# A change to a kernel

A Trainium2 kernel in raw Bass. Each change is traced through the code before it is run; then its result is given, and at the end why.

## The inputs

From the reference program:

~~~python
kernel_name = 'mk_gnn_resnorm_d4_gnn_r8_7e25ef'
~~~

The reference program's inputs, by name, type and shape:

~~~text
x: float32 [6250, 64]
src: int32 [206250]
dst: int32 [206250]
edge_attr_32: float32 [206250, 32]
edge_weight: float32 [206250]
edge_weight_n2: float32 [206250]
L0_gnn_W_low: float32 [64, 64]
L0_gnn_W_high: float32 [64, 64]
L0_gnn_W_mlp: float32 [64, 64]
L0_gnn_av_low: float32 [64, 1]
L0_gnn_av_high: float32 [64, 1]
L0_gnn_av_mlp: float32 [64, 1]
L0_gnn_att_vec: float32 [3, 3]
L1_gnn_u: float32 [16, 1]
L1_gnn_W1: float32 [97, 128]
L1_gnn_b1: float32 [128]
L1_gnn_W2: float32 [128, 64]
L1_gnn_b2: float32 [64]
L2_gnn_g: float32 [64, 256]
L2_gnn_mu: float32 [4, 2]
L2_gnn_sigma: float32 [4, 2]
L2_gnn_root: float32 [64, 64]
L2_gnn_bias: float32 [64]
L3_gnn_W1: float32 [64, 160]
L3_gnn_b1: float32 [64]
L3_gnn_W2: float32 [64, 64]
L3_gnn_b2: float32 [64]
L3_gnn_w_ih: float32 [192, 64]
L3_gnn_w_hh: float32 [192, 64]
L3_gnn_b_ih: float32 [192]
L3_gnn_b_hh: float32 [192]
~~~

## The kernel

This version passes the check below. Parts that the changes do not touch are left out, as marked.

~~~python
import concourse.bass as bass
from concourse import mybir
from contextlib import ExitStack
P = 128
CB = 32
BE = P * CB
SC = 10
SR = P * SC
NR = 4
SUB = 7
D = 64
F = 32
RW = F + 4
AT_DST, AT_LOW, AT_HIGH, AT_SRC = F, F + 1, F + 2, F + 3
HID = 128
W = 128
# ... lines 17 to 35 left out
    z.n, z.e, z.NBK, z.EP = n, e, blocks, blocks * BE
    z.NT, z.NP, z.NB = tiles, tiles * P, tiles // TB
# ... lines 38 to 46 left out
def at(g, size=1):
    return bass.ds(g * size, size)
# ... lines 49 to 64 left out
    def sb(name, shape, dt=fp32):
        return ctx.enter_context(nc.sbuf_tensor(name, shape, dt))
    def ps(name, shape, dt=fp32):
        return ctx.enter_context(nc.psum_tensor(name, shape, dt))
    def sem(name):
        return nc.alloc_semaphore(name)
    return sb, ps, sem
def setup(nc, z, k, a):
    NBK = z.NBK
    with ExitStack() as ctx:
        sb, ps, sem = make(nc, ctx)
# ... lines 76 to 103 left out
        x_in = sem("x_in")
# ... lines 105 to 118 left out
            def _(act):
                act.dma_start(src_g[:, :], a["src_rows"].rearrange("(g e) -> g e", g=NBK)).then_inc(rows_loaded, 16)
                act.dma_start(dst_i[:, :], a["dst_pc"]).then_inc(dst_loaded, 16)
                act.wait_ge(lo_ready, 1)
                act.dma_start(a["lo_d"], lo_b[:, :]).then_inc(lo_out, 16)
                act.wait_ge(lo_out, 16)
# ... lines 125 to 196 left out
def placing(nc, z, k, a):
    NT, NBK, HC = z.NT, z.NBK, CB // 2
    BK = 8
    with ExitStack() as ctx:
        sb, ps, sem = make(nc, ctx)
        row = [sb(f"row{j}", [P, CB, RW]) for j in range(3)]
# ... lines 203 to 216 left out
        grid = [sb(f"grid{j}", [P, NT, RW]) for j in range(3)]
        dst_f = sb("dst_f", [P, NT])
        drel = [sb(f"drel{j}", [P, NT]) for j in range(3)]
# ... lines 220 to 233 left out
        row_in = [sem(f"row_in{j}") for j in range(3)]
        rows_out = [sem(f"rows_out{j}") for j in range(3)]
        lo_in = sem("lo_in")
        grid_in = [sem(f"grid_in{j}") for j in range(3)]
# ... lines 238 to 241 left out
            sem(n) for n in ("hot_ready", "lo_hot_ready", "cum_ready", "upto_ready", "found_ready", "found_read",
                             "sec_ready", "tot_ready", "place_ready", "val_ready", "hot16_ready", "sub_done", "grid_used",
                             "drel_ready", "deg_ready", "ones16_set", "placing_starts"))
        NS = NT // SUB
        gv = a["pay_d"][0:z.grid_rows, :].rearrange("(b l s) w -> b l (s w)", l=P, s=NT)
# ... lines 247 to 253 left out
        with nc.Block() as block:
            @block.sync
            def _(sp):
                def load_grid(b, i, j):
                    sp.wait_ge(rows_out[j], i * (CB * 16) + CB * 16)
                    sp.sem_inc(starts, 1)
                    sp.wait_ge(grid_used, b + 1)
                    sp.sem_inc(starts, 1)
                    sp.dma_start(grid[j][:, :, :].rearrange("p s w -> p (s w)"),
                                 gv[at(b)].rearrange("b l w -> (b l) w")).then_inc(grid_in[j], 16)
# ... lines 264 to 279 left out
            def _(pool):
                def stage(b, i, j):
                    pool.wait_ge(filled[j], i * 32 + 32)
                    pool.wait_ge(row_in[j], i * 16 + 16)
                    pool.wait_ge(place_ready, b + 1)
                    pool.sem_inc(k.pool_steps, 1)
                    for c in range(CB):
                        pool.indirect_dma_start(a["pay_d"][:, :], bass.IndirectOffsetOnAxis(ap=place[j][:, c:c + 1], axis=0),
                                                row[j][:, c, :], None).then_inc(rows_out[j], 16)
                over_thirds(pool, NBK, stage)
            @block.scalar
            def _(act):
                sc = nc.scalar
                def keep(b, i, j):
                    act.wait_ge(drel_ready, b + 1)
                    act.dma_start(a["drel_d"][at(b)].rearrange("b p s -> (b p) s"), drel[j][:, :]).then_inc(drel_out[j], 16)
                    act.wait_ge(deg_ready, b + 1)
                    act.dma_start(a["deg_w_d"][at(b), :], deg_w[j][:, :]).then_inc(deg_out[j], 16)
                def mark(b, i, j):
                    for u in range(NS):
                        act.wait_ge(val_ready, b * NS + (u + 1))
                        sc.activation(hot16[u % 2][:, :], onehot[u % 2][:, :, :].rearrange("p s w -> p (s w)"),
                                      ACT.Copy).then_inc(hot16_ready, 1)
# ... lines 303 to 318 left out
            def _(pe):
                mm = nc.tensor.matmul
# ... lines 321 to 373 left out
            def _(dve):
# ... lines 375 to 392 left out
                def ranks(b):
                    for h in range(2):
                        part = slice(h * HC, (h + 1) * HC)
# ... lines 396 to 491 left out
def over_rounds(eng, z, k, body):
    thirds = z.NBK // 3
    rounds = n_rounds(eng, k)
# ... lines 495 to 502 left out
def over_triples(eng, z, k, prepare, finish):
    thirds = z.NBK // 3
    rounds = n_rounds(eng, k)
# ... lines 506 to 514 left out
def n_rounds(eng, k):
    return eng.value_load(k.counts_i[0:1, 0:1], min_val=1, max_val=NR)
# ... lines 517 to 522 left out
def layer0_rest(nc, z, k, a):
    NBK = z.NBK
    with ExitStack() as ctx:
        sb, ps, sem = make(nc, ctx)
        row = [sb(f"r0_row{j}", [P, SC, RW]) for j in range(3)]
# ... lines 528 to 546 left out
        row_in = [sem(f"r0_row_in{j}") for j in range(3)]
        x_in = [sem(f"r0_x_in{j}") for j in range(3)]
# ... lines 549 to 551 left out
        with nc.Block() as block:
            @block.sync
            def _(sp):
                sp.dma_start(deg_w[:, :], a["deg_w_d"].rearrange("(a g) w -> a (g w)", a=1)).then_inc(deg_in, 16)
                def body(n, m, b, j, r):
                    sp.wait_ge(free, n + 1)
                    sp.sem_inc(k.sync_steps, 1)
                    sp.dma_start(row[j][:, :, :].rearrange("p c w -> p (c w)"),
                                 sv[bass.ds(b * NR + r, 1)].rearrange("k p w -> (k p) w")).then_inc(row_in[j], 16)
                    sp.dma_start(zv[at(b)], a["none"]).then_inc(cleared, 16)
                    sp.dma_start(dv[at(b)], a["far"]).then_inc(cleared, 16)
                over_rounds(sp, z, k, body)
                sp.dma_start(a["drel_d"][NR * NBK].rearrange("p s -> (p s)"), a["far"][0, 0:P * z.NT]).then_inc(cleared, 16)
                rounds = n_rounds(sp, k)
# ... lines 566 to 571 left out
            def _(pool):
                def body(n, m, b, j, r):
                    pool.wait_ge(row_in[j], m * 16 + 16)
                    pool.sem_inc(k.pool_steps, 1)
                    for c in range(SC):
                        pool.indirect_dma_start(xs[j][:, c, :], None, a["x"][:, :],
                                                bass.IndirectOffsetOnAxis(ap=row[j][:, c, AT_SRC:AT_SRC + 1].bitcast(i32), axis=0)
                                                ).then_inc(x_in[j], 16)
                over_rounds(pool, z, k, body)
            @block.scalar
            def _(act):
                count = n_windows(act, k)
                def body(n, m, b, j, r):
                    before = windows_before(act, z, k, m)
                    with act.Fori(0, count) as w:
                        act.wait_ge(onehot_ready[j], before + m + w + 1)
                        nc.scalar.activation(hot16[j][:, :], onehot[j][:, :, :].rearrange("p c w -> p (c w)"),
                                             ACT.Copy).then_inc(hot16_ready[j], 1)
                over_rounds(act, z, k, body)
            @block.tensor
            def _(pe):
                mm = nc.tensor.matmul
# ... lines 594 to 685 left out
def layer0_nodes(nc, z, k, a):
    with ExitStack() as ctx:
        sb, ps, sem = make(nc, ctx)
# ... lines 689 to 705 left out
        consts_in, x_in, staged, mm, relu, feats, sig, logit, expd, eps_in, eps_out, done = (
# ... lines 707 to 811 left out
        sb, ps, sem = make(nc, ctx)
# ... lines 813 to 822 left out
    NT = z.NT
    with ExitStack() as ctx:
        sb, ps, sem = make(nc, ctx)
# ... lines 826 to 836 left out
            def _(pe):
                nc.tensor.matmul(below[:, :], k.after[:, :], k.cnt_sec[:, :], start=True, stop=True).then_inc(sums, 1)
                nc.tensor.matmul(total[:, :], k.ones[:, :], k.cnt_sec[:, :], start=True, stop=True).then_inc(sums, 1)
            @block.gpsimd
            def _(pool):
                pool.iota(steps_i[:, :], pattern=[[4096, z.pairs]], base=3 * 2048, channel_multiplier=0).then_inc(iotas, 1)
                pool.iota(trash_i[:, :], pattern=[[P, 3 * SC]], base=z.SR4, channel_multiplier=1).then_inc(iotas, 1)
# ... lines 844 to 874 left out
def layer1_scatter(nc, z, k, a):
    NT = z.NT
    with ExitStack() as ctx:
        sb, ps, sem = make(nc, ctx)
        row = [sb(f"s_row{j}", [P, SC, RW]) for j in range(3)]
        place = [sb(f"s_place{j}", [P, SC], i32) for j in range(3)]
        nothing = sb("s_nothing", [P, 4 * RW])
# ... lines 882 to 889 left out
        ident_b = sb("s_ident_b", [P, P], bf16)
# ... lines 891 to 897 left out
        turned = ps("s_turned", [P, 2, 1024], bf16)
        cum = ps("s_cum", [P, 512])
        found = ps("s_found", [P, 512])
        row_in = [sem(f"s_row_in{j}") for j in range(3)]
# ... lines 902 to 908 left out
        with nc.Block() as block:
# ... lines 910 to 921 left out
                def body(n, m, b, j, r):
                    sp.wait_ge(rows_out[j], m * (SC * 16) + 16)
                    sp.sem_inc(k.sync_steps, 1)
                    sp.dma_start(row[j][:, :, :].rearrange("p c w -> p (c w)"),
                                 sv[bass.ds(b * NR + r, 1)].rearrange("k p w -> (k p) w")).then_inc(row_in[j], 16)
                over_rounds(sp, z, k, body)
            @block.gpsimd
            def _(pool):
# ... lines 930 to 936 left out
                def body(n, m, b, j, r):
                    pool.wait_ge(place_ready, n + 1)
                    pool.sem_inc(k.pool_steps, 1)
                    for c in range(SC):
                        pool.indirect_dma_start(a["sorted_d"][:, :], bass.IndirectOffsetOnAxis(ap=place[j][:, c:c + 1], axis=0),
                                                row[j][:, c, :], None).then_inc(rows_out[j], 16)
                over_rounds(pool, z, k, body)
                rounds = pool.value_load(k.counts_i[0:1, 0:1], min_val=1, max_val=NR)
# ... lines 945 to 948 left out
            def _(act):
                sc = nc.scalar
                def body(n, m, b, j, r):
                    act.wait_ge(keys_ready, n + 1)
                    sc.activation(keys[:, :, :], key[:, :].unsqueeze(2).to_broadcast([P, SC, P]), ACT.Copy).then_inc(bc_in, 1)
                    act.wait_ge(turned_ready, n + 1)
                    sc.activation(lo_hot[:, 0:8 * P], turned[:, 0, :], ACT.Copy).then_inc(lo_hot_ready, 1)
                    sc.activation(lo_hot[:, 8 * P:SC * P], turned[:, 1, 0:2 * P], ACT.Copy).then_inc(lo_hot_ready, 1)
                over_rounds(act, z, k, body)
            @block.tensor
            def _(pe):
                mm = nc.tensor.matmul
# ... lines 961 to 1033 left out
def layer1_scan(nc, z, k, a):
    TU = 4
    S = TU * P
    with ExitStack() as ctx:
        sb, ps, sem = make(nc, ctx)
# ... lines 1039 to 1052 left out
        laid, key_laid, turned, keys_ready, same_ready, cut_ready, scanned, back_ready, st_ready, starts = (
            sem(n) for n in ("laid_out", "key_laid_out", "turned", "keys_ready", "same_ready", "cut_ready", "scanned", "back_ready", "st_ready", "store_starts"))
        with nc.Block() as block:
            @block.sync
            def _(sp):
                pairs = scan_pairs(sp, z, k)
                def step(j, b):
                    wait(sp, laid, j - 1)
                    wait(sp, key_laid, j - 1)
                    sp.sem_inc(starts, 1)
                    for q in range(4):
                        sp.dma_start(ld[b][:, q, :], quarter(a["sorted_d"], z, pairs, q, j)).then_inc(ld_in[b], 16)
                over_pairs(sp, pairs, step)
# ... lines 1066 to 1146 left out
            def _(dve):
                v = nc.vector
                def step(j, b):
# ... lines 1150 to 1153 left out
                    first = isinstance(j, int) and j == 0
# ... lines 1155 to 1161 left out
def layer1_nodes(nc, z, k, a):
    Z = 3 * F + 2
    with ExitStack() as ctx:
        sb, ps, sem = make(nc, ctx)
# ... lines 1166 to 1190 left out
        with nc.Block() as block:
            @block.sync
            def _(sp):
                sp.dma_start(w1[0:Z - 1, :], a["L1_gnn_W1"]).then_inc(consts_in, 16)
                sp.dma_start(w1[Z - 1:Z, :], a["L1_gnn_b1"].rearrange("(a h) -> a h", a=1)).then_inc(consts_in, 16)
                sp.dma_start(w2[:, :], a["L1_gnn_W2"]).then_inc(consts_in, 16)
                sp.dma_start(b2[:, :], a["L1_gnn_b2"].rearrange("(a h) -> a h", a=1).to_broadcast([P, D])).then_inc(consts_in, 16)
                sp.dma_start(u[:, :], a["L1_gnn_u"][0:1, :].to_broadcast([P, 1])).then_inc(consts_in, 16)
                pairs = scan_pairs(sp, z, k)
                for q in range(3):
                    sp.dma_start(edge[:, q, :], quarter(a["scan_d"], z, pairs, q + 1, -1)[P - 1:P, 3 * 2 * F:4 * 2 * F]
                                 .to_broadcast([P, 2 * F])).then_inc(edge_in, 16)
            @block.gpsimd
            def _(pool):
                for t in range(z.NT):
                    pool.indirect_dma_start(ends[:, t, :], None, a["scan_d"][:, :],
                                            bass.IndirectOffsetOnAxis(ap=k.end_i[:, t:t + 1], axis=0)).then_inc(ends_in, 16)
            @block.vector
            def _(dve):
# ... lines 1210 to 1228 left out
                def features(b):
# ... lines 1230 to 1233 left out
                    for q in range(4):
                        part = ends[:, at(b, TB), :] if q == 3 else edge[:, q, :].unsqueeze(1).to_broadcast([P, TB, 2 * F])
# ... lines 1236 to 1294 left out
        sb, ps, sem = make(nc, ctx)
# ... lines 1296 to 1304 left out
def layer2_tables(nc, z, k, a):
    with ExitStack() as ctx:
        sb, ps, sem = make(nc, ctx)
# ... lines 1308 to 1319 left out
        with nc.Block() as block:
            @block.sync
            def _(sp):
                sp.dma_start(mu[:, :, :], a["L2_gnn_mu"].unsqueeze(0).to_broadcast([P, 4, 2])).then_inc(consts_in, 16)
                sp.dma_start(sigma[:, :, :], a["L2_gnn_sigma"].unsqueeze(0).to_broadcast([P, 4, 2])).then_inc(consts_in, 16)
                sp.wait_ge(xg_ready, 2)
                sp.dma_start(a["xg_d"].rearrange("(t p) w -> p t w", p=P), xg[:, :, :]).then_inc(xg_out, 16)
                sp.wait_ge(xg_out, 16)
            @block.gpsimd
            def _(pool):
                pool.tensor_copy(xg[:, :, 0:D], k.x[:, :].rearrange("p (t d) -> p t d", d=D)).then_inc(xg_ready, 1)
            @block.scalar
            def _(act):
# ... lines 1333 to 1336 left out
                def keep(b, s):
                    source = left[b % 2] if s else scaled[b % 2][:, :, :, :].rearrange("p t k d -> p (t k d)")
                    nc.scalar.activation(k.y[s][:, b * TB:(b + 1) * TB, :].rearrange("p t w -> p (t w)"), source[:, :],
                                         ACT.Copy).then_inc(part_ready, 1)
# ... lines 1341 to 1348 left out
            def _(dve):
# ... lines 1350 to 1382 left out
                def rest(b, s, source):
                    part = k.y[s][:, b * TB:(b + 1) * TB, :].rearrange("p t w -> p (t w)")
                    dve.wait_ge(part_ready, 3 * b + s + 1)
                    v.tensor_tensor(left[b % 2][:, :], source, part, ALU.subtract).then_inc(left_ready, 1)
# ... lines 1387 to 1394 left out
def layer2_edges(nc, z, k, a):
    NBK, NT = z.NBK, z.NT
    NS = NT // SUB
    with ExitStack() as ctx:
        sb, ps, sem = make(nc, ctx)
        row = [sb(f"g_row{j}", [P, SC, RW]) for j in range(3)]
        xs = [sb(f"g_x{j}", [P, SC, D + 4]) for j in range(3)]
        drel = [sb(f"g_drel{j}", [P, NT]) for j in range(3)]
        val = sb("g_val", [P, SC, 4, D])
        hot = [sb(f"g_hot{u}", [P, SUB, W], bf16) for u in range(NS)]
# ... lines 1405 to 1409 left out
        win_s = ps("g_win_s", [P, 2, 512])
        row_in = [sem(f"g_row_in{j}") for j in range(3)]
        drel_in = [sem(f"g_drel_in{j}") for j in range(3)]
# ... lines 1413 to 1418 stand in the diff
            def _(sp):
                def load_drel(n, j):
                    sp.dma_start(drel[j][:, :], a["drel_d"][at(n)].rearrange("n p s -> (n p) s")).then_inc(drel_in[j], 16)
                def body(n, m, b, j, r):
                    sp.wait_ge(free, n + 1)
                    sp.sem_inc(k.sync_steps, 1)
                    load_drel(n, j)
                    sp.dma_start(row[j][:, :, :].rearrange("p c w -> p (c w)"),
                                 sv[bass.ds(b * NR + r, 1)].rearrange("k p w -> (k p) w")).then_inc(row_in[j], 16)
                over_rounds(sp, z, k, body)
                rounds = n_rounds(sp, k)
                sp.wait_ge(free, rounds * NBK + 1)
                sp.sem_inc(k.sync_steps, 1)
                load_drel(rounds * NBK, 0)
            @block.gpsimd
            def _(pool):
                def body(n, m, b, j, r):
                    pool.wait_ge(row_in[j], m * 16 + 16)
                    pool.sem_inc(k.pool_steps, 1)
                    for c in range(SC):
# ... lines 1439 to 1441 left out
                        pool.indirect_dma_start(xs[j][:, c, :], None, a["xg_d"][:, :],
                                                bass.IndirectOffsetOnAxis(ap=row[j][:, c, AT_SRC:AT_SRC + 1].bitcast(i32), axis=0)
                                                ).then_inc(x_in[j], 16)
                over_rounds(pool, z, k, body)
            @block.tensor
            def _(pe):
                mm = nc.tensor.matmul
                count = n_windows(pe, k)
                def body(n, m, b, j, r):
                    before = windows_before(pe, z, k, n)
                    pe.wait_ge(fast_read, n + 1)
                    for u in range(NS):
                        pe.wait_ge(hot_ready, n * NS + (u + 1))
                        for s in range(SUB):
                            t = u * SUB + s
                            for h in range(2):
                                for q in range(3):
# ... lines 1459 to 1464 stand in the diff
                        for c in range(SC):
                            for h in range(2):
                                last = mm(win_s[:, h, 0:WS], val[:, c, 2 * h:2 * h + 2, :].rearrange("p k d -> p (k d)"),
# ... lines 1468 to 1473 stand in the diff
                dve.sem_inc(free, 3)
                dve.sem_inc(fast_read, 1)
                dve.sem_inc(hot_used, NS)
                def hots(n, m, j):
                    dve.wait_ge(drel_in[j], m * 16 + 16)
                    for u in range(NS):
                        dve.wait_ge(hot_used, n * NS + (u + 1))
                        v.tensor_tensor(hot[u][:, :, :], k.iota[:, :].unsqueeze(1).to_broadcast([P, SUB, W]),
                                        drel[j][:, u * SUB:(u + 1) * SUB].unsqueeze(2).to_broadcast([P, SUB, W]),
                                        ALU.is_equal).then_inc(hot_ready, 1)
# ... lines 1484 to 1487 left out
                def second(n, m, b, j):
                    dve.wait_ge(row_in[j], m * 16 + 16)
# ... lines 1490 to 1493 left out
                    dve.wait_ge(x_in[j], m * (SC * 16) + SC * 16)
# ... lines 1495 to 1521 left out
def layer2_nodes(nc, z, k, a):
    with ExitStack() as ctx:
        sb, ps, sem = make(nc, ctx)
# ... lines 1525 to 1535 left out
        consts_in, staged, turned, xt_ready, mm, products_read, eps_in, eps_out, done = (
# ... lines 1537 to 1539 left out
        with nc.Block() as block:
            @block.sync
            def _(sp):
                gv = a["L2_gnn_g"].rearrange("i (h two d) -> two i h d", h=2, two=2)
                for two in range(2):
                    sp.dma_start(g_w[two * D:(two + 1) * D, :, :], gv[two]).then_inc(consts_in, 16)
                sp.dma_start(root_w[:, :], a["L2_gnn_root"]).then_inc(consts_in, 16)
                sp.dma_start(bias[:, :], a["L2_gnn_bias"].rearrange("(a h) -> a h", a=1).to_broadcast([P, D])).then_inc(consts_in, 16)
# ... lines 1548 to 1586 left out
            def _(dve):
                v = nc.vector
                dve.wait_ge(consts_in, 16 * 4)
                with dve.Fori(0, z.NB) as b:
                    dve.drain()
                    dve.wait_ge(mm, b + 1)
                    part = lambda kk: pb[:, kk, 0:TB * D].rearrange("p (t d) -> p t d", d=D)
# ... lines 1594 to 1612 left out
        sb, ps, sem = make(nc, ctx)
# ... lines 1614 to 1617 left out
def layer3_tables(nc, z, k, a):
    with ExitStack() as ctx:
        sb, ps, sem = make(nc, ctx)
# ... lines 1621 to 1629 left out
        consts_in, staged, turned, xt_ready, products, pq_ready, one_set, zero_out, pq_out = (
# ... lines 1631 to 1637 left out
        with nc.Block() as block:
# ... lines 1639 to 1659 left out
            def _(dve):
# ... lines 1661 to 1665 left out
                for b in range(z.NB):
                    part, q = parts[b % 2], k.pq[:, b * TB:(b + 1) * TB, D:2 * D]
# ... lines 1668 to 1677 left out
                    v.tensor_copy(part[:, :, 2, :], left[:, :, :]).then_inc(parts_ready, 1)
            @block.scalar
            def _(act):
                sc = nc.scalar
                for b in range(z.NB):
                    wait(act, turned, b)
                    sc.activation(xs[:, :], k.x[:, b * TB * D:(b + 1) * TB * D], ACT.Copy).then_inc(staged, 1)
                    act.wait_ge(turned, b + 1)
                    wait(act, products, b)
                    for h, (t0, t1_) in enumerate(halves):
                        sc.activation(xt[0:D, t0 * P:t1_ * P], xt_ps[:, h, 0:(t1_ - t0) * P], ACT.Copy).then_inc(xt_ready, 1)
                    act.wait_ge(products, b + 1)
                    for h, (t0, t1_) in enumerate(halves):
                        sc.activation(k.pq[:, b * TB + t0:b * TB + t1_, :],
                                      pq_ps[:, h, 0:(t1_ - t0) * P].rearrange("p (t d) -> p t d", d=P), ACT.Copy).then_inc(pq_ready, 1)
            @block.tensor
            def _(pe):
                pe.wait_ge(consts_in, 16 * 3)
                pe.wait_ge(one_set, 3)
                for b in range(z.NB):
# ... lines 1698 to 1702 left out
                    last.then_inc(turned, 1)
# ... lines 1704 to 1709 left out
def layer3_edges(nc, z, k, a):
    NBK, NT = z.NBK, z.NT
    NS = NT // SUB
    SA = 4
    SB = SUB - SA
    LAG = 3
# ... lines 1716 to 1731 stand in the diff
        parts = [sb(f"m_parts{u}", [P, SUB, 4 * D], bf16) for u in range(RING)]
# ... lines 1733 to 1751 stand in the diff
                             "m_pre_ready", "m_added", "m_hi_ready", "m_left_ready", "m_mid_ready", "m_lo_ready", "m_hid_used", "m_fast_ready", "m_turned_s", "m_copied_s",
                             "m_pre_s_ready", "m_added_s", "m_hid_s_ready", "m_onehot_ready", "m_win_ready", "m_kept", "m_row_kept"))
        sv = sec_view(z, a)
        gv = a["pay_d"][0:z.grid_rows, :].rearrange("(b l s) w -> b l (s w)", l=P, s=NT)
        with nc.Block() as block:
            @block.sync
            def _(sp):
                sp.wait_ge(consts_set, 1)
                for c in range(SA):
# ... lines 1761 to 1784 stand in the diff
                    pool.wait_ge(row_in[j], m * 16 + 16)
                    pool.sem_inc(k.pool_steps, 1)
                    for c in range(SC):
# ... lines 1788 to 1790 left out
                        pool.indirect_dma_start(ps_x[j][:, c, :], None, a["from_src_d"][:, :],
                                                bass.IndirectOffsetOnAxis(ap=row[j][:, c, AT_SRC:AT_SRC + 1].bitcast(i32), axis=0)
                                                ).then_inc(x_in[j], 16)
                        pool.indirect_dma_start(qs_x[j][:, c, :], None, a["from_dst_d"][:, :],
                                                bass.IndirectOffsetOnAxis(ap=row[j][:, c, AT_DST:AT_DST + 1].bitcast(i32), axis=0)
                                                ).then_inc(x_in[j], 16)
                over_rounds(pool, z, k, body)
            @block.tensor
            def _(pe):
                mm, turn = nc.tensor.matmul, nc.tensor.transpose
                count = n_windows(pe, k)
# ... lines 1802 to 1820 stand in the diff
                        mm(out[:, first * D:(first + size) * D], ea_t[u % 2][0:size * F, o:o + P], w_four[0:size * F, 0:size * D],
# ... lines 1822 to 1832 stand in the diff
                    for s in range(SUB):
                        end = u == NS - 1 and s == SUB - 1
                        def high():
                            return mm(win[:, :], parts[u % RING][:, s, 0:2 * D], hot[u][:, s, :], start=(u == 0 and s == 0), stop=end)
                        def low():
                            return mm(win[:, :], parts[u % RING][:, s, 2 * D:4 * D], hot[u][:, s, :], start=False, stop=False)
# ... lines 1839 to 1845 left out
                def turn_second(n, m, j):
                    pe.wait_ge(row_kept, n + 1)
                    pe.wait_ge(added_s, n + 1)
                    for t in range(3):
                        c = slice(t * SA, min((t + 1) * SA, SC))
                        size = (c.stop - c.start) * F
                        last = turn(pre_s[0:size, 0, t * P:(t + 1) * P], ea_row[:, t * SA * F:t * SA * F + size], k.ident[:, :])
                    last.then_inc(turned_s, 1)
                def before_relu_second(n):
                    pe.wait_ge(copied_s, n * 2 + 2)
                    pe.wait_ge(added_s, n + 1)
                    for t in range(3):
                        size = min((t + 1) * SA, SC) - t * SA
                        o = (t % 2) * SA * D
                        last = mm(pre_s[:, t // 2, o:o + size * D], ea_s[0:size * F, t * P:(t + 1) * P], w_four[0:size * F, 0:size * D],
                                  start=True, stop=True)
# ... lines 1862 to 1868 stand in the diff
                        if u + 1 < NS:
                            turn_in(n, j, u + 1)
                        before_relu(n, j, u)
# ... lines 1872 to 1877 left out
                    with pe.Fori(0, count) as w:
                        pe.wait_ge(hid_s_ready, n + 1)
                        pe.wait_ge(onehot_ready, before + n + w + 1)
                        for c in range(SC):
                            last = mm(win_s[:, :], hid_s[:, c * D:(c + 1) * D], onehot[:, c, :], start=(c == 0), stop=(c == SC - 1))
# ... lines 1883 to 1885 left out
                over_rounds(pe, z, k, body)
            @block.scalar
            def _(act):
                sc = nc.scalar
# ... lines 1890 to 1899 stand in the diff
                    sc.activation(parts[u % RING][:, :, 0:D], hid[u % 3][:, :].rearrange("p (s d) -> p s d", d=D), ACT.Relu).then_inc(hi_ready, 1)
# ... lines 1901 to 1910 stand in the diff
                    for u in range(NS):
                        if u + 1 < NS:
                            copies(n, u + 1)
                        if u == 1:
                            act.wait_ge(row_in[j], m * 16 + 16)
# ... lines 1916 to 1922 stand in the diff
                            sc.activation(ea_s[0:2 * F, 2 * P:3 * P], pre_s[0:2 * F, 0, 2 * P:3 * P], ACT.Copy).then_inc(copied_s, 1)
                        if u == 5:
                            act.wait_ge(added_s, n + 2)
                            sc.activation(hid_s[:, :], hid_s[:, :], ACT.Relu).then_inc(hid_s_ready, 1)
# ... lines 1927 to 1929 left out
                    middle(n, NS - 1)
                over_rounds(act, z, k, body)
            @block.vector
# ... lines 1933 to 1939 stand in the diff
                dve.sem_inc(fast_ready, 1)
                dve.sem_inc(added_s, 1)
                dve.sem_inc(added, 2)
                def bf_hot(n, j, u):
                    v.tensor_tensor(hot[u][:, :, :], k.iota[:, :].unsqueeze(1).to_broadcast([P, SUB, W]),
                                    drel[j][:, u * SUB:(u + 1) * SUB].unsqueeze(2).to_broadcast([P, SUB, W]),
                                    ALU.is_equal).then_inc(hot_ready, 1)
                def add_src(n, u):
                    dve.wait_ge(pre_ready, n * NS + (u + NS + 2))
                    v.tensor_tensor(hid[u % 3][:, :].rearrange("p (s d) -> p s d", d=D),
                                    pre[u % 2][:, 0:SUB * D].rearrange("p (s d) -> p s d", d=D),
                                    k.pq[:, u * SUB:(u + 1) * SUB, 0:D], ALU.add).then_inc(added, 1)
                def take_high(n, u):
                    dve.wait_ge(hi_ready, n * NS + (u + 1))
                    v.scalar_tensor_tensor(left[u % RING][:, :].rearrange("p (s d) -> p s d", d=D),
                                           hid[u % 3][:, :].rearrange("p (s d) -> p s d", d=D), 0.0,
                                           parts[u % RING][:, :, 0:D], ALU.max, ALU.subtract).then_inc(left_ready, 1)
                def take_middle(n, u):
                    dve.wait_ge(mid_ready, n * NS + (u + 1))
                    v.tensor_tensor(parts[u % RING][:, :, 2 * D:3 * D], left[u % RING][:, :].rearrange("p (s d) -> p s d", d=D),
                                    parts[u % RING][:, :, D:2 * D], ALU.subtract).then_inc(lo_ready, 1)
                def expand():
                    v.tensor_tensor(onehot[:, :, :], k.steps[:, :].unsqueeze(1).to_broadcast([P, SC, WS]),
                                    rel[:, :].unsqueeze(2).to_broadcast([P, SC, WS]), ALU.is_equal)
                    dve.drain().then_inc(onehot_ready, 1)
                def second(n, m, b, j):
                    dve.wait_ge(row_in[j], m * 16 + 16)
                    v.tensor_copy(dst_f[:, :], row[j][:, :, AT_DST].bitcast(i32))
                    v.tensor_scalar(cols[:, :], k.shift[:, :], k.base[0:1, at(b)], float(z.NP), ALU.add, ALU.min)
                    dve.drain()
                    v.tensor_scalar(rel[:, :], dst_f[:, :], k.base[:, at(b)], None, ALU.subtract)
                    dve.drain()
# ... lines 1972 to 1980 stand in the diff
                def body(n, m, b, j, r):
                    before = windows_before(dve, z, k, n)
                    base = dve.value_load(k.base_i[0:1, at(b)], min_val=0, max_val=z.n)
                    nxt, nj = n + 1, (j + 1) % 3
                    for u in range(NS):
# ... lines 1986 to 1990 left out
                        if u == LAG:
                            dve.wait_ge(drel_in[nj], (m + (j == 2)) * 16 + 16)
# ... lines 1993 to 1995 left out
                        else:
                            bf_hot(nxt, nj, u - LAG)
                        if u == 1:
# ... lines 1999 to 2009 stand in the diff
                    take_middle(n, NS - 1)
                    with dve.Fori(0, count) as w:
                        col = dve.value_load(cols[0:1, bass.ds(w, 1)], min_val=0, max_val=z.NP)
# ... lines 2013 to 2018 left out
                    v.tensor_tensor(k.acc0[:, bass.ds(base, W)], win[:, :], k.acc0[:, bass.ds(base, W)], ALU.add).then_inc(fast_ready, 1)
# ... lines 2020 to 2022 left out
def layer3_nodes(nc, z, k, a):
    GT = 4 * D
    with ExitStack() as ctx:
        sb, ps, sem = make(nc, ctx)
# ... lines 2027 to 2043 left out
        (consts_in, ones_set, staged, turned, copied, summed, gates_ready, rz_ready, n_ready, n_done, eps_in, eps_out, done) = (
            sem(n) for n in ("n_consts", "n_ones", "n_staged", "n_turned", "n_copied", "n_summed", "gates_ready", "rz_ready",
                             "n_ready", "n_done", "n_var_ready", "n_std_ready", "x4_ready"))
        halves = ((0, 4), (4, TB))
        with nc.Block() as block:
            @block.sync
            def _(sp):
                sp.dma_start(w2[0:D, :], a["L3_gnn_W2"]).then_inc(consts_in, 16)
                sp.dma_start(w2[D:2 * D, :], a["L3_gnn_W2"]).then_inc(consts_in, 16)
                sp.dma_start(deg[:, :], a["deg_d"].rearrange("(a n) -> a n", a=1)).then_inc(consts_in, 16)
                sp.dma_start(w_ih[0:D, :], a["L3_gnn_w_ih"]).then_inc(consts_in, 16)
                sp.dma_start(w_hh[0:D, :], a["L3_gnn_w_hh"]).then_inc(consts_in, 16)
                sp.dma_start(b2[:, :], a["L3_gnn_b2"].rearrange("(a h) -> a h", a=1)).then_inc(consts_in, 16)
                sp.dma_start(w_ih[D:D + 1, :], a["L3_gnn_b_ih"].rearrange("(a h) -> a h", a=1)).then_inc(consts_in, 16)
                sp.dma_start(w_hh[D:D + 1, :], a["L3_gnn_b_hh"].rearrange("(a h) -> a h", a=1)).then_inc(consts_in, 16)
# ... lines 2059 to 2065 left out
            def _(act):
                sc = nc.scalar
                def stage(b):
                    sc.activation(xs[:, :], k.x[:, at(b, TB * D)], ACT.Copy).then_inc(staged, 1)
                    sc.activation(hs[:, :], k.acc0[:, at(b, TB * P)], ACT.Copy).then_inc(staged, 1)
                    sc.activation(dg[:, :], deg[:, at(b, TB * P)], ACT.Copy).then_inc(staged, 1)
                def copies(b):
                    act.wait_ge(turned, b + 1)
# ... lines 2074 to 2147 left out
        sb, ps, sem = make(nc, ctx)
# ... lines 2149 to 2152 left out
            def _(sp):
                sp.dma_start(out[0:full * P, :].rearrange("(t p) d -> p t d", p=P),
                             k.x[:, 0:full * D].rearrange("p (t d) -> p t d", d=D)).then_inc(out_done, 16)
                if rest:
                    sp.dma_start(out[full * P:z.n, :], k.x[0:rest, full * D:(full + 1) * D]).then_inc(out_done, 16)
                sp.wait_ge(out_done, 16 + 16 * (rest > 0))
def build(nc, n, e, a, out, stop=None):
    z = sizes(n, e)
    with ExitStack() as ctx:
        sb, ps, sem = make(nc, ctx)
# ... lines 2163 to 2167 left out
        k.ident = sb("ident", [P, P])
        k.before = sb("before", [P, P])
        k.after = sb("after", [P, P])
        k.iota = sb("iota", [P, P])
        k.steps = sb("steps_ws", [P, WS])
        k.iota_p = sb("iota_p", [P, 1])
# ... lines 2174 to 2179 left out
        k.win_at = sb("win_at", [1, NR * z.NBK], i32)
        k.shift = sb("shift", [1, MW])
        k.cnt_dst = sb("cnt_dst", [P, z.NT])
        k.cnt_src = sb("cnt_src", [P, z.NT])
        k.cnt_sec = sb("cnt_sec", [P, z.NT])
# ... lines 2185 to 2195 stand in the diff
        a["deg_d"] = dram("deg_d", (z.NP,))
        a["xg_d"] = dram("xg_d", (z.NP, D + 4))
        a["from_src_d"] = dram("from_src_d", (z.NP, D))
        a["from_dst_d"] = dram("from_dst_d", (z.NC, D))
        a["parts_d"] = dram("parts_d", (z.NC, 3 * D), bf16)
# ... lines 2201 to 2272 left out
~~~

## The check

Each version is built for the chip and then run in the instruction-level simulator with its race detector on. The run must end, and the outputs must be finite and agree with the reference within bounds. A version can fail by a data race, a semaphore race, a deadlock, NaN or inf, wrong values, a read of memory that it has not written, or a refusal by the build. The simulator fills memory that was never written with NaN and refuses most reads of bytes that still belong to an earlier tile.

## Change 1, to the kernel above

~~~diff
--- before.py
+++ after.py
@@ -1413,6 +1413,10 @@
         x_in = [sem(f"g_x_in{j}") for j in range(3)]
         free, hot_ready, hot_used, fast_ready, fast_read, onehot_ready, win_ready = (
             sem(n) for n in ("g_free", "g_hot_ready", "g_hot_used", "g_fast_ready", "g_fast_read", "g_onehot_ready", "g_win_ready"))
+        turned, copied = sem("g_drel_turned"), sem("g_drel_copied")
+        stored = [sem(f"g_drow_stored{j}") for j in range(3)]
+        drow = [sb(f"g_drow{j}", [z.NT, P], bf16) for j in range(3)]
+        drel_t = ps("g_drel_t", [P, 512])[0:z.NT, 0:P]
         sv = sec_view(z, a)
         with nc.Block() as block:
             @block.sync
@@ -1459,6 +1463,11 @@
                                     last = mm(win[:, h, 0:W], k.y[q][:, t, h * P:(h + 1) * P], hot[u][:, s, :],
                                               start=(t == 0 and q == 0), stop=(t == NT - 1 and q == 2))
                         last.then_inc(hot_used, 1)
+                        if u == 3:
+                            pe.wait_ge(drel_in[j], m * 16 + 16)
+                            pe.wait_ge(copied, n + 1)
+                            pe.sem_inc(k.act_steps, 1)
+                            nc.tensor.transpose(drel_t[:, :], drel[j][:, :], k.ident[:, :]).then_inc(turned, 1)
                     pe.sem_inc(fast_ready, 1)
                     with pe.Fori(0, count) as w:
                         pe.wait_ge(onehot_ready, before + n + w + 1)
@@ -1468,6 +1477,22 @@
                                           onehot[:, c, :], start=(c == 0), stop=(c == SC - 1))
                         last.then_inc(win_ready, 1)
                 over_rounds(pe, z, k, body)
+            @block.scalar
+            def _(act):
+                act.sem_inc(copied, 1)
+                for j in range(3):
+                    act.sem_inc(stored[j], 16)
+                def body(n, m, b, j, r):
+                    act.wait_ge(turned, n + 1)
+                    act.wait_ge(stored[j], m * 16 + 16)
+                    nc.scalar.activation(drow[j][:, :], drel_t[:, :], ACT.Copy).then_inc(copied, 1)
+                    act.wait_ge(copied, n + 2)
+                    act.dma_start(a["drow_d"][at(n)].rearrange("n s p -> (n s) p"), drow[j][:, :]).then_inc(stored[j], 16)
+                over_rounds(act, z, k, body)
+                rounds = n_rounds(act, k)
+                for j in range(3):
+                    act.wait_ge(stored[j], rounds * (NBK // 3 * 16) + 16)
+                    act.sem_inc(k.act_steps, 1)
             @block.vector
             def _(dve):
                 v = nc.vector
@@ -1716,16 +1741,15 @@
     RING = LAG + 1
     with ExitStack() as ctx:
         sb, ps, sem = make(nc, ctx)
-        grid = [sb(f"m_grid{j}", [P, NT, RW]) for j in range(3)]
+        grid = sb("m_grid", [P, NT, RW])
         drel = [sb(f"m_drel{j}", [P, NT]) for j in range(3)]
         row = [sb(f"m_row{j}", [P, SC, RW]) for j in range(3)]
         q_win = [sb(f"m_q_win{j}", [W, 3 * D], bf16) for j in range(3)]
         ps_x = [sb(f"m_from_src{j}", [P, SC, D]) for j in range(3)]
         qs_x = [sb(f"m_from_dst{j}", [P, SC, D]) for j in range(3)]
         w_four = sb("m_w_four", [P, SA * D])
-        ident_b = sb("m_ident_b", [P, P], bf16)
         hot = [sb(f"m_hot{u}", [P, SUB, W], bf16) for u in range(NS)]
-        hot_t = [sb(f"m_hot_t{u}", [W, SUB * P], bf16) for u in range(2)]
+        hot_t = [sb(f"m_hot_t{j}", [W, NT * P], bf16) for j in range(3)]
         ea_t = [sb(f"m_ea_t{u}", [P, 2 * P]) for u in range(2)]
         hid = [sb(f"m_hid{u}", [P, SUB * D]) for u in range(3)]
         left = [sb(f"m_left{u}", [P, SUB * D]) for u in range(RING)]
@@ -1733,19 +1757,20 @@
         ea = [sb(f"m_ea{j}", [P, NT * F]) for j in range(3)]
         ea_row = sb("m_ea_row", [P, SC * F])
         ea_s = sb("m_ea_s", [P, 3 * P])
-        both = sb("m_both", [P, SC * D])
         hid_s = sb("m_hid_s", [P, SC * D])
         onehot = sb("m_onehot", [P, SC, WS])
         dst_f = sb("m_dst_f", [P, SC])
         rel = sb("m_rel", [P, SC])
         cols = sb("m_cols", [1, MW], i32)
-        turn_ps = ps("m_turn_ps", [W, 1024], bf16)
-        ea_ps = ps("m_ea_ps", [P, 512])
+        ea_ps = [ps(f"m_ea_ps{u}", [P, 512]) for u in range(2)]
         pre = [ps(f"m_pre{u}", [P, 512]) for u in range(2)]
         pre_s = ps("m_pre_s", [P, 2, 512])
         win = ps("m_win", [P, 512])[:, 0:W]
         win_s = ps("m_win_s", [P, 512])[0:D, 0:WS]
-        grid_in, drel_in, row_in, x_in, q_in = ([sem(f"m_{what}_in{j}") for j in range(3)] for what in ("grid", "drel", "row", "x", "q"))
+        drel_in, row_in, x_in, q_in = ([sem(f"m_{what}_in{j}") for j in range(3)] for what in ("drel", "row", "x", "q"))
+        grid_in = sem("m_grid_in")
+        drow_in = [sem(f"m_drow_in{j}") for j in range(3)]
+        marked = sem("m_marked")
         (consts_in, consts_set, free, hot_ready, turned, copied, pre_ready, added, hi_ready, left_ready, mid_ready, lo_ready, hid_used, fast_ready,
          turned_s, copied_s, pre_s_ready, added_s, hid_s_ready, onehot_ready, win_ready, kept, row_kept) = (
             sem(n) for n in ("m_consts_in", "m_consts_set", "m_free", "m_hot_ready", "m_turned", "m_copied",
@@ -1761,24 +1786,30 @@
                     sp.dma_start(w_four[c * F:(c + 1) * F, c * D:(c + 1) * D], a["L3_gnn_W1"][2 * D:2 * D + F, :]).then_inc(consts_in, 16)
                 def load_drel(n, j):
                     sp.dma_start(drel[j][:, :], a["drel_d"][at(n)].rearrange("n p s -> (n p) s")).then_inc(drel_in[j], 16)
-                def load_grid(b, j):
-                    sp.dma_start(grid[j][:, :, :].rearrange("p s w -> p (s w)"),
-                                 gv[at(b)].rearrange("b l w -> (b l) w")).then_inc(grid_in[j], 16)
+                def load_drow(n, j):
+                    sp.dma_start(hot_t[j][:, :], a["drow_d"][at(n)].rearrange("n s p -> n (s p)").to_broadcast([W, NT * P])).then_inc(drow_in[j], 16)
+                def load_grid(n, b):
+                    sp.wait_ge(kept, n + 1)
+                    sp.sem_inc(k.sync_steps, 1)
+                    sp.dma_start(grid[:, :, :].rearrange("p s w -> p (s w)"),
+                                 gv[at(b)].rearrange("b l w -> (b l) w")).then_inc(grid_in, 16)
                 def body(n, m, b, j, r):
                     base = sp.value_load(k.base_i[0:1, at(b)], min_val=0, max_val=z.n)
                     sp.wait_ge(free, n + 1)
                     sp.sem_inc(k.sync_steps, 1)
                     load_drel(n, j)
+                    load_drow(n, j)
                     sp.dma_start(row[j][:, :, :].rearrange("p c w -> p (c w)"),
                                  sv[bass.ds(b * NR + r, 1)].rearrange("k p w -> (k p) w")).then_inc(row_in[j], 16)
-                    load_grid(b, j)
                     sp.dma_start(q_win[j][:, :], a["parts_d"][bass.ds(base, W), :]).then_inc(q_in[j], 16)
+                    load_grid(n, b)
                 over_rounds(sp, z, k, body)
                 rounds = n_rounds(sp, k)
                 sp.wait_ge(free, rounds * NBK + 1)
                 sp.sem_inc(k.sync_steps, 1)
                 load_drel(rounds * NBK, 0)
-                load_grid(0, 0)
+                load_drow(0, 0)
+                load_grid(rounds * NBK, 0)
             @block.gpsimd
             def _(pool):
                 def body(n, m, b, j, r):
@@ -1802,19 +1833,17 @@
                 pe.sem_inc(pre_ready, NS + 1)
                 pe.sem_inc(hid_used, NS + 1)
                 pe.sem_inc(pre_s_ready, 1)
-                pe.wait_ge(consts_set, 2 + RING)
+                pe.wait_ge(consts_set, 1 + RING)
                 pe.wait_ge(consts_in, 16 * SA)
                 def turn_in(n, j, u):
-                    pe.wait_ge(hot_ready, n * NS + (u + 1))
-                    pe.wait_ge(copied, n * (3 * NS) + (3 * u + 1))
-                    for s in range(SUB):
-                        turn(turn_ps[:, s * P:(s + 1) * P], hot[u][:, s, :], ident_b[:, :])
-                    o = (u % 2) * 2 * P
+                    pe.wait_ge(copied, n * (2 * NS) + (2 * u + 1 if u else 3))
                     first, second = u * SUB * F, (u * SUB + SA) * F
-                    turn(ea_ps[:, o:o + P], ea[j][:, first:first + SA * F], k.ident[:, :])
-                    turn(ea_ps[0:SB * F, o + P:o + 2 * P], ea[j][:, second:second + SB * F], k.ident[:, :]).then_inc(turned, 1)
+                    turn(ea_ps[u % 2][:, 0:P], ea[j][:, first:first + SA * F], k.ident[:, :])
+                    turn(ea_ps[u % 2][0:SB * F, P:2 * P], ea[j][:, second:second + SB * F], k.ident[:, :]).then_inc(turned, 1)
                 def before_relu(n, j, u):
-                    pe.wait_ge(copied, n * (3 * NS) + (3 * u + 4))
+                    pe.wait_ge(copied, n * (2 * NS) + (2 * u + 5))
+                    if u == 0:
+                        pe.wait_ge(marked, n + 1)
                     pe.wait_ge(added, n * NS + (u + 1))
                     out = pre[u % 2]
                     for first, size, o in ((0, SA, 0), (SA, SB, P)):
@@ -1822,11 +1851,12 @@
                            start=True, stop=False)
                         for s in range(first, first + size):
                             for q in range(3):
-                                last = mm(out[:, s * D:(s + 1) * D], hot_t[u % 2][:, s * P:(s + 1) * P],
+                                last = mm(out[:, s * D:(s + 1) * D], hot_t[j][:, (u * SUB + s) * P:(u * SUB + s + 1) * P],
                                           q_win[j][:, q * D:(q + 1) * D], start=False,
                                           stop=(q == 2 and s == first + size - 1))
                     last.then_inc(pre_ready, 1)
                 def reduce(n, u):
+                    pe.wait_ge(hot_ready, n * NS + (u + 1))
                     pe.wait_ge(lo_ready, n * NS + (u + 1))
                     if u == 0:
                         pe.wait_ge(fast_ready, n + 1)
@@ -1862,7 +1892,7 @@
                     last.then_inc(pre_s_ready, 1)
                 def body(n, m, b, j, r):
                     before = windows_before(pe, z, k, n)
-                    pe.wait_ge(kept, n + 1)
+                    pe.wait_ge(kept, n + 2)
                     pe.wait_ge(q_in[j], m * 16 + 16)
                     turn_in(n, j, 0)
                     for u in range(NS):
@@ -1890,10 +1920,8 @@
                 def copies(n, u):
                     act.wait_ge(turned, n * NS + (u + 1))
                     act.wait_ge(pre_ready, n * NS + (u + NS))
-                    sc.activation(hot_t[u % 2][:, :], turn_ps[:, 0:SUB * P], ACT.Copy).then_inc(copied, 1)
-                    o = (u % 2) * 2 * P
-                    sc.activation(ea_t[u % 2][:, 0:P], ea_ps[:, o:o + P], ACT.Copy).then_inc(copied, 1)
-                    sc.activation(ea_t[u % 2][0:SB * F, P:2 * P], ea_ps[0:SB * F, o + P:o + 2 * P], ACT.Copy).then_inc(copied, 1)
+                    sc.activation(ea_t[u % 2][:, 0:P], ea_ps[u % 2][:, 0:P], ACT.Copy).then_inc(copied, 1)
+                    sc.activation(ea_t[u % 2][0:SB * F, P:2 * P], ea_ps[u % 2][0:SB * F, P:2 * P], ACT.Copy).then_inc(copied, 1)
                 def high(n, u):
                     act.wait_ge(added, n * NS + (u + 3))
                     act.wait_ge(hid_used, n * NS + (u + (NS - 1 if u < LAG else NS + 2 - RING)))
@@ -1901,10 +1929,11 @@
                 def middle(n, u):
                     act.wait_ge(left_ready, n * NS + (u + 1))
                     sc.activation(parts[u % RING][:, :, D:2 * D], left[u % RING][:, :].rearrange("p (s d) -> p s d", d=D), ACT.Copy).then_inc(mid_ready, 1)
-                def keep(m, j):
-                    act.wait_ge(grid_in[j], m * 16 + 16)
-                    sc.activation(ea[j][:, :].rearrange("p (s f) -> p s f", f=F), grid[j][:, :, 0:F], ACT.Copy).then_inc(kept, 1)
-                act.sem_inc(copied, 1)
+                def keep(n, j):
+                    act.wait_ge(grid_in, n * 16 + 16)
+                    sc.activation(ea[j][:, :].rearrange("p (s f) -> p s f", f=F), grid[:, :, 0:F], ACT.Copy).then_inc(kept, 1)
+                act.sem_inc(copied, 3)
+                act.sem_inc(kept, 1)
                 keep(0, 0)
                 def body(n, m, b, j, r):
                     copies(n, 0)
@@ -1916,7 +1945,7 @@
                             act.wait_ge(pre_s_ready, n + 1)
                             sc.activation(ea_row[:, :].rearrange("p (c f) -> p c f", f=F), row[j][:, :, 0:F], ACT.Copy).then_inc(row_kept, 1)
                         if u == 6:
-                            keep(m + (j == 2), (j + 1) % 3)
+                            keep(n + 1, (j + 1) % 3)
                         if u == 3:
                             act.wait_ge(turned_s, n + 1)
                             sc.activation(ea_s[:, 0:2 * P], pre_s[:, 0, 0:2 * P], ACT.Copy).then_inc(copied_s, 1)
@@ -1933,7 +1962,6 @@
             def _(dve):
                 v = nc.vector
                 v.memset(w_four[:, :], 0.0).then_inc(consts_set, 1)
-                v.tensor_copy(ident_b[:, :], k.ident[:, :]).then_inc(consts_set, 1)
                 for part in parts:
                     v.memset(part[:, :, 3 * D:4 * D], 0.0).then_inc(consts_set, 1)
                 dve.sem_inc(free, 3)
@@ -1972,9 +2000,12 @@
                     expand()
                 def second_sum(n, m, j):
                     dve.wait_ge(x_in[j], m * (2 * SC * 16) + 2 * SC * 16)
-                    v.tensor_tensor(both[:, :], ps_x[j][:, :, :].rearrange("p c d -> p (c d)"),
-                                    qs_x[j][:, :, :].rearrange("p c d -> p (c d)"), ALU.add)
+                    v.tensor_tensor(ps_x[j][:, :, :], ps_x[j][:, :, :], qs_x[j][:, :, :], ALU.add)
                 count = n_windows(dve, k)
+                def mark(n, m, j):
+                    dve.wait_ge(drow_in[j], m * 16 + 16)
+                    v.tensor_scalar(hot_t[j][:, :], hot_t[j][:, :], k.iota_p[:, 0:1], None, ALU.is_equal).then_inc(marked, 1)
+                mark(0, 0, 0)
                 dve.wait_ge(drel_in[0], 16)
                 for u in range(NS - LAG):
                     bf_hot(0, 0, u)
@@ -1999,11 +2030,14 @@
                             second(n, m, b, j)
                         if u == 3:
                             second_sum(n, m, j)
+                        if u == 5:
+                            mark(nxt, m + (j == 2), nj)
                         if u == 4:
                             dve.drain()
                             dve.wait_ge(pre_s_ready, n + 2)
                             for h, part in ((0, slice(0, 8 * D)), (1, slice(8 * D, SC * D))):
-                                v.tensor_tensor(hid_s[:, part], pre_s[:, h, 0:part.stop - part.start], both[:, part], ALU.add)
+                                v.tensor_tensor(hid_s[:, part], pre_s[:, h, 0:part.stop - part.start],
+                                                ps_x[j][:, :, :].rearrange("p c d -> p (c d)")[:, part], ALU.add)
                             dve.drain().then_inc(added_s, 1)
                     take_high(n, NS - 1)
                     take_middle(n, NS - 2)
@@ -2185,11 +2219,13 @@
         k.cnt_grid = sb("cnt_grid", [P, z.NT])
         k.sync_steps = sem("sync_steps")
         k.pool_steps = sem("pool_steps")
+        k.act_steps = sem("act_steps")
         dram = lambda name, shape, dt=fp32: nc.dram_tensor(name, shape, dt).ap()
         a["span_d"] = dram("span_d", (z.NBK, 2))
         a["lo_d"] = dram("lo_d", (z.NBK, BE), bf16)
         a["pay_d"] = dram("pay_d", (z.grid_rows + z.sec_rows, RW))
         a["drel_d"] = dram("drel_d", (NR * z.NBK + 1, P, z.NT))
+        a["drow_d"] = dram("drow_d", (NR * z.NBK, z.NT, P), bf16)
         a["deg_w_d"] = dram("deg_w_d", (z.NBK, W))
         a["sorted_d"] = dram("sorted_d", (z.SR4 + 3 * SR, RW))
         a["scan_d"] = dram("scan_d", (z.scan_rows, 2 * F))
~~~

### Trace

1. The hunks in order.
- layer2_edges: new semaphores `turned`, `copied`, `stored[3]`, SBUF `drow[3]` [NT, P] bf16, one PSUM bank `drel_t`.
- layer2 PE: at u == 3 a transpose of `drel[j]` into `drel_t`.
- layer2 ACT: a new block that copies `drel_t` to `drow[j]` and stores it to `drow_d`.
- layer3 buffers: `grid` goes from three to one, `ident_b`, `both`, `turn_ps` go, `hot_t` becomes three of [W, NT*P] bf16, `ea_ps` becomes two banks; semaphores `grid_in` (single), `drow_in`, `marked`.
- layer3 SP: `load_drow`, and `load_grid` last in the body behind `kept`.
- layer3 PE: new `copied`, `marked`, `kept` counts; the `hot_ready` wait moves to `reduce`.
- layer3 ACT: two copies per u, `copied` starts at 3, `kept` at 1.
- layer3 DVE: `mark`, and `both` replaced by an in-place sum in `ps_x[j]`.
- build: `act_steps`, and `drow_d` (NR*NBK, NT, P) bf16.

2. Is the layer 2 transpose legal? Input `drel[j]` is [128, NT] fp32 and the output [NT, 128] fp32 in its own bank. `u == 6` is needed in layer 3 for `keep`, so NS is at least 7; with NS = 7, NT = 49 and the tile fits in 128 partitions. It falls inside the open `win` group, but the Trainium skill's PSUM page limits the clearing of written bits to the bank of the output, so `win` keeps its sums. Different bank, so closed.

3. Counts of the layer 2 handshake. `copied` starts at 1. For n = 0 PE needs 1, transposes, `turned` = 1; ACT needs 1, `stored[0]` needs 16 and has 16, the copy makes `copied` 2, ACT waits for 2 and stores. For n = 1 PE needs 2, so `drel_t` has been read. For n = 3 (j = 0, m = 1) `stored[0]` needs 32, met only by the first store. At the end each slot needs rounds*(NBK//3)*16 + 16: every store has landed before the block ends. `act_steps` is never waited on in the printed lines. No cycle here.

4. Can SP overwrite `drel[j]` before PE has transposed it? `load_drel` waits `free` n + 1 with `free` starting at 3, so block n + 3 needs DVE's increment for block n. The printed `hots` for n + 1 waits `hot_used` at (n+1)*NS + u + 1; with NS preset, that means block n's matmuls u are complete, and the u = 4 increment follows the transpose on PE, whose matmuls complete in program order. If `free` is raised after those, the order holds. The increment of `free` in layer 2 lies in left-out lines, so this stays an unproved point; no printed line shows it early.

5. Values. `drow[s, p]` = `drel[p, s]`, stored as (s p). The broadcast puts it on all 128 partitions and `mark` gives `hot_t[w, s*P+p]` = (drel[p, s] == w). That equals the former transpose of `hot`. bf16 holds integers to 256 exactly, and larger or far values do not round into 0..127. The slice `(u * SUB + s) * P` matches the layout. The formula is preserved.

6. Space in layer 3. For NT = 49: `hot_t` is 3*12544 = 37632 bytes; removed are 2*7056 (grid), 256, 2560 and 3584, together 20512. Net growth is 17120 bytes per partition. The total needs WS and the constants of left-out lines, so it cannot be formed. PSUM: ea_ps 2, pre 2, pre_s 2, win, win_s = 8 banks, the same number as before.

7. `grid` as one buffer. `kept` starts at 1, so `load_grid(0)` passes; `keep(0, 0)` needs `grid_in` 16 and gives `kept` 2. `load_grid(1)` needs 2, so the copy out of `grid` is done before the overwrite, and only one load is in flight on `grid_in`. ACT at body n, u == 6 runs `keep(n + 1)`, needing (n+1)*16+16. At the end the SP load needs rounds*NBK + 1, which `keep(rounds*NBK-1)` supplies, and the last `keep` finds its data. PE's `kept` n + 2 is `keep(n)`.

8. Does moving `load_grid` last starve anyone? SP reaches body n + 1 after `kept` n + 1, that is `keep(n-1)`, run by ACT in body n - 2. DVE in body n needs `drel_in` and `drow_in` of n + 1, and SP then needs only `free` n + 2 and that `kept`. ACT in body n needs `load_grid(n+1)`, which needs `keep(n)` from body n - 1. Every dependence points backward.

9. `copied` in layer 3. After copies(n, u) it is 3 + 14n + 2(u+1) for NS = 7. `before_relu` waits 14n + 2u + 5: exact. `turn_in(u)` for u >= 1 waits 14n + 2u + 1, that is copies through u - 2, which covers the last reader of bank u%2. For u = 0 it waits 14n + 3, all of block n - 1, needed since u = 6 also uses bank 0. PE writes bank (u+1)%2 while ACT reads bank u%2, so no bank conflict.

10. `hot_t[j]` lifetimes. The DMA for n + 3 follows `free`. The same `free` gates the load of `q_win[j]`, read by the very matmuls that read `hot_t[j]`, so the passing order already covers them. `mark(0)` makes `marked` 1, and body n at u == 5 makes n + 2; PE waits n + 1 at u == 0. `drow_in[nj]` uses m + (j == 2), matching the slot; the closing `load_drow(0, 0)` feeds the last `mark`.

11. Does PE lose an ordering by the moved `hot_ready`? The removed block's two waits are `hot_ready` and `copied`. The remaining reader of `hot[u]` is `reduce`, which now waits n*NS + u + 1 itself. The early readers are gone, and hot's rewrite is against `reduce` as earlier.

12. `ps_x` in place. `second_sum` at u == 3 writes it, `dve.drain()` at u == 4 separates the reads. Refill by the pool follows `row_in` behind `free`, which must come after `q_win`'s last use, later than u == 4. `consts_set` gives 1 + RING increments with the identity copy gone, matching PE's wait. `iota_p` is an fp32 [P, 1] scalar: legal.

13. `drow_d` rows read are rows n < rounds*NBK, all written in layer 2, plus row 0 again; none is unwritten.

14. Weighing: no fault is found on printed lines. The riskiest new access is the single `grid` and the layer-wide `hot_t`; `sp.wait_ge(kept, n + 1)` and the `free` order already proved for `q_win` close them. What remains is layer 2's unseen `free` against the transpose (a possible race) and the unsummed SBUF total (a possible refusal). A pass is the forecast.

Verdict before the run: it passes the check (chance of passing: 73 in 100).

### Result

The version passed the check. It also gave the right result on a Trainium2 chip.

## Why change 1 passed

A near version failed with a data race:

~~~text
PsumBankConflict: PSUM bank conflict (core 0): Activation READ(m_ea_ps) and the earlier PE WRITE(m_ea_ps) both use PSUM bank 0, partitions 0-31, and nothing orders them: the earlier instruction is PE instruction #30648 and engine Activation is only synchronized with PE instructions through #30646.
Prior Instruction I-16272 :  PE Matmult out=[dt.float32@m_ea_ps_set+384:[[512, 96], [1, 128]]] in=[dt.float32@ident_set:[[128, 128], [1, 128]], dt.float32@m_ea0_set+352:[[1568, 128], [1, 96]]] start_tensor_calc=True stop_tensor_calc=True is_transpose=True tile_size=(128, 128) tile_position=(0, 0)  update:S[m_turned]++1
[cut]
~~~

From that version to this one:

~~~diff
--- before.py
+++ after.py
@@ -1763,5 +1763,5 @@
         rel = sb("m_rel", [P, SC])
         cols = sb("m_cols", [1, MW], i32)
-        ea_ps = ps("m_ea_ps", [P, 512])
+        ea_ps = [ps(f"m_ea_ps{u}", [P, 512]) for u in range(2)]
         pre = [ps(f"m_pre{u}", [P, 512]) for u in range(2)]
         pre_s = ps("m_pre_s", [P, 2, 512])
@@ -1838,8 +1838,7 @@
                 def turn_in(n, j, u):
                     pe.wait_ge(copied, n * (2 * NS) + (2 * u + 1 if u else 3))
-                    o = (u % 2) * 2 * P
                     first, second = u * SUB * F, (u * SUB + SA) * F
-                    turn(ea_ps[:, o:o + P], ea[j][:, first:first + SA * F], k.ident[:, :])
-                    turn(ea_ps[0:SB * F, o + P:o + 2 * P], ea[j][:, second:second + SB * F], k.ident[:, :]).then_inc(turned, 1)
+                    turn(ea_ps[u % 2][:, 0:P], ea[j][:, first:first + SA * F], k.ident[:, :])
+                    turn(ea_ps[u % 2][0:SB * F, P:2 * P], ea[j][:, second:second + SB * F], k.ident[:, :]).then_inc(turned, 1)
                 def before_relu(n, j, u):
                     pe.wait_ge(copied, n * (2 * NS) + (2 * u + 5))
@@ -1922,7 +1921,6 @@
                     act.wait_ge(turned, n * NS + (u + 1))
                     act.wait_ge(pre_ready, n * NS + (u + NS))
-                    o = (u % 2) * 2 * P
-                    sc.activation(ea_t[u % 2][:, 0:P], ea_ps[:, o:o + P], ACT.Copy).then_inc(copied, 1)
-                    sc.activation(ea_t[u % 2][0:SB * F, P:2 * P], ea_ps[0:SB * F, o + P:o + 2 * P], ACT.Copy).then_inc(copied, 1)
+                    sc.activation(ea_t[u % 2][:, 0:P], ea_ps[u % 2][:, 0:P], ACT.Copy).then_inc(copied, 1)
+                    sc.activation(ea_t[u % 2][0:SB * F, P:2 * P], ea_ps[u % 2][0:SB * F, P:2 * P], ACT.Copy).then_inc(copied, 1)
                 def high(n, u):
                     act.wait_ge(added, n * NS + (u + 3))
~~~

The place where the near version broke is `turn_in`. Its wait is `2 * u + 1 if u else 3`. `copied` starts at 3 and gains two per group, so after group u of block n it is 14n + 2u + 5. For u of 1 or more, the wait of 14n + 2u + 1 therefore covers copies only through u - 2, so PE may transpose group u while Activation still copies group u - 1.

`ea_ps[u % 2]` over two `ps` tensors makes this safe, because the two accesses fall in different banks. The bank's last reader, group u - 2 (for u = 1, group 5 of the earlier block), is covered by the wait, and u = 0 waits for all of the earlier block.

The near version kept the same waits with one `[P, 512]` tensor split by `o`. In its message, +384 is `o + P` with o = 256, and +352 is (7 + 4) * 32. That is the second transpose of u = 1. The Activation read is likely the copy of u = 0: same bank, other columns.

The earlier kernel used one bank safely because `3 * u + 1` waited for every copy of u - 1.

The Trainium skill's PSUM page gives the rule: engines are kept apart by bank and quadrant, not by address. The message reports that conflict on partitions 0-31.

The trace in hindsight. Step 9 decided it: its counts 14n + 2u + 1, 14n + 2u + 5 and 14n + 3 recount correctly, and it pairs the bank written with the other bank read. Step 14 ranked other accesses as riskiest; the near run failed at `ea_ps`, which it did not list.

NS = 7 and NT = 49, assumed in step 2, are confirmed by the message: 1568 / 32 = 49. Step 6 could not total SBUF; the accepted build settles that it fits. Steps 4, 10 and 12 leaned on increments of `free` in left-out lines; the race detector found nothing there in this run, but the lines remain unseen.

To carry over. When a wait is loosened so that TensorE may write one group while ScalarE still reads the one before, check that the two groups lie in different PSUM banks; disjoint columns of one bank are not enough.
